# A change to a kernel

A Trainium2 kernel in raw Bass for eight cores. Each change is traced through the code before it is run; then its result is given, and at the end why.

## The inputs

The reference program's inputs, by name, type and shape, before any split over the cores:

~~~text
L0_attn_x: float32 [4, 512, 512]
L0_attn_Wqk_w: float32 [128, 512]
L0_attn_Wqk_b: float32 [128]
L0_attn_Wv_w: float32 [64, 512]
L0_attn_Wv_b: float32 [64]
L0_attn_Wo_w: float32 [512, 64]
L0_attn_Wo_b: float32 [512]
L0_ffn_base_W: float32 [512, 512]
L0_ffn_base_b: float32 [512]
L0_ffn_router_W: float32 [15, 512]
L0_ffn_router_b: float32 [15]
L0_ffn_A: float32 [8, 16, 512]
L0_ffn_B: float32 [8, 512, 16]
L0_ffn_expert_map: int32 [15]
L0_c: float32 [4, 512]
L0_wmod: float32 [512, 3072]
L1_attn_wq: float32 [512, 512]
L1_attn_wk: float32 [512, 128]
L1_attn_wv: float32 [512, 128]
L1_attn_wo: float32 [512, 512]
L1_ffn_W: float32 [512, 512]
L1_ffn_b: float32 [512]
L1_ffn_Wq: float32 [256, 512]
L1_ffn_Wk: float32 [256, 512]
L1_ffn_A: float32 [8, 16, 512]
L1_ffn_Bm: float32 [8, 512, 16]
L1_c: float32 [4, 512]
L1_wmod: float32 [512, 3072]
~~~

## The kernel

This version passes the check below. Parts that the changes do not touch are left out, as marked.

~~~python
import concourse.bass as bass
from concourse import mybir
from contextlib import ExitStack
F32 = mybir.dt.float32
F32R = mybir.dt.float32r
BF16 = mybir.dt.bfloat16
I32 = mybir.dt.int32
ALU = mybir.AluOpType
ACT = mybir.ActivationFunctionType
AX = mybir.AxisListType
CORES = 8
P = 128
D = 512
N = 512
TT = N // P
CH = D // P
OWN = P // 2
NQ = TT * OWN
UT = NQ // P
EPS = 1e-5
GATE_MIN = 0.25
NEG = -1e30
BIG = 3e38
# ... lines 24 to 30 stand in the diff
BLK = 32
STACK = 3 * BLK
JW = 4
HALF = P // 2
# ... lines 35 to 37 left out
PAD = VALS - HD0
# ... lines 39 to 46 left out
         [(2 * s + j, kt) for s in range(1, H0 // 2) for kt in range(TT) for j in range(2)]
PAIRS0 = [(s, kt) for s in range(H0 // 2) for kt in range(TT)]
# ... lines 49 to 61 stand in the diff
    def add(job, bank, reads=1):
        n, r = jobs.get(bank, 0), reads_done.get(bank, 0)
        table[job] = (bank, n, r, r + reads)
        jobs[bank], reads_done[bank] = n + 1, r + reads
    add("mod0.0", "A"), add("mod0.1", "T")
    for c, bank in enumerate(("X0", "X1", "X2", "K0")):
# ... lines 68 to 74 left out
    for _, what, *which in BETWEEN0:
        add(f"mx0.{which[0]}" if what == "mx" else f"{what}{which[0]}.{which[1]}", "T")
    add("pv0", "A", 2)
    for j, bank in enumerate(("K2", "K0")):
# ... lines 79 to 85 stand in the diff
        add(f"t1.{c}", bank)
    add("ar0.0", "X2", 2), add("ar0.1", "K2", 2)
# ... lines 88 to 94 stand in the diff
    add("sk1.0", "X0", 2), add("sq1.0.0", "X2"), add("sq1.0.1", "X1")
# ... lines 96 to 102 left out
        if what in ("mx", "sq"):
# ... lines 104 to 107 left out
        bank = ("A", "X2")[quad % 2]
# ... lines 109 to 112 left out
    for u, bank in enumerate(("X0", "X1")):
        add(f"nt1.3.{u}", bank, 2)
# ... lines 115 to 121 stand in the diff
    return table
def ahead0(unit):
# ... lines 124 to 126 left out
JOBS = job_table()
GATES = (2, 5)
# ... lines 129 to 131 left out
def build(nc, t):
    with ExitStack() as ctx:
        def sb(name, shape, dt=F32):
            return ctx.enter_context(nc.sbuf_tensor(name, shape, dt))
        def sem(name):
            return ctx.enter_context(nc.semaphore(name))
        x = sb("x", [P, TT, D])
        xq = sb("xq", [P, UT, D])
# ... lines 140 to 145 left out
        vals = sb("vals", [P, PAD + TT * KV * HALF])
# ... lines 147 to 153 stand in the diff
        wsum = sb("wsum", [P, 2, D])
        wqk0 = sb("wqk0", [P, CH, P])
# ... lines 156 to 161 left out
        wv1 = sb("wv1", [P, CH, P])
        wq1 = sb("wq1", [P, CH, D])
        wo1 = sb("wo1", [P, CH, D])
# ... lines 165 to 167 left out
        bv = sb("bv", [P, H0 * HD0])
        brout = sb("brout", [P, NMAP])
# ... lines 170 to 175 stand in the diff
        maskk_f = sb("maskk_f", [P, P])
        maskk = sb("maskk", [P, P], BF16)
# ... lines 178 to 184 stand in the diff
        c_in = sb("c_in", [P, 2 * CH])
        c_e = sb("c_e", [P, 2 * CH])
        silu = sb("silu", [P, 2 * CH])
        modc = sb("modc", [P, 2, 6, CH])
        gsign = sb("gsign", [P, D], BF16)
        gate = sb("gate", [P, 2, D])
# ... lines 191 to 214 left out
        qk_hi, qk_lo = hTR, hTL
# ... lines 216 to 221 stand in the diff
        ps = {k: ctx.enter_context(nc.psum_tensor(k, [P, 512], F32)) for k in BANKS}
# ... lines 223 to 231 stand in the diff
        s_rows = sem("max_rows_set")
# ... lines 233 to 238 stand in the diff
        s_bn, s_stats, s_var, s_rstd, s_xn = sem("bn"), sem("stats"), sem("vareps"), sem("rstd"), sem("xn")
        s_shift, s_xn_last = sem("norm_shift"), sem("xn_last")
        s_mhi, s_mlo = sem("max_high"), sem("max_low")
        s_pv = sem("values_done")
# ... lines 243 to 245 left out
        def bank(job):
            return ps[JOBS[job][0]]
        def free(eng, job):
            b, _, r, _ = JOBS[job]
            if r:
                eng.wait_ge(read[b], r)
        def filled(eng, job):
            b, n, _, _ = JOBS[job]
            eng.wait_ge(full[b], n + 1)
        def drained(eng, job, short=0):
            b, _, _, r = JOBS[job]
            eng.wait_ge(read[b], r - short)
        def fill(job):
            return full[JOBS[job][0]]
        def drain(job):
            return read[JOBS[job][0]]
# ... lines 262 to 276 left out
        def _(sp):
            def chunks(w):
                return w.rearrange("(c p) n -> p c n", p=P)
            def row_to_all(dst, v, s):
                sp.dma_start(dst, v.rearrange("(a n) -> a n", a=1).to_broadcast([P, v.shape[0]])).then_inc(s, 16)
# ... lines 282 to 293 stand in the diff
            sp.dma_start(consts[:, :], t["consts"]).then_inc(ld["consts"], 16)
            for q in range(TT):
                sp.dma_start(x[:, q, :], t["x"][q * P:(q + 1) * P, :]).then_inc(ld[f"x{q}"], 16)
            load_mod(0, 0)
# ... lines 298 to 318 stand in the diff
            sp.dma_start(wq1[:, :, :], chunks(t["wq1"])).then_inc(ld["kvq1"], 16)
            sp.dma_start(wv1[:, :, :], chunks(t["wv1"])).then_inc(ld["kvq1"], 16)
            wo_rows = t["wo1"].rearrange("(pr a half p) n -> pr p half a n", pr=2, a=2, half=2)
# ... lines 322 to 329 stand in the diff
            row_to_all(bias[:, :], t["b1"], ld["bias1"])
            filled(sp, "y1.3")
            sp.dma_start(wB[:, :], t["wB1"]).then_inc(ld["b1"], 16)
            for q in range(TT):
# ... lines 334 to 339 stand in the diff
            sp.dma_start(wA1[:, :, :], chunks(t["wA1"])).then_inc(ld["a1"], 16)
            for u in range(UT):
                parts = column_parts(u)
# ... lines 343 to 347 left out
        def _(gp):
# ... lines 349 to 355 left out
            gp.memset(ones[:, :], 1.0).then_inc(s_init, 1)
            gp.memset(pick[:, :, :].bitcast(F32), 0.0).then_inc(s_init, 1)
            gp.memset(mpad[:, :, :].bitcast(F32), 0.0).then_inc(s_init, 1)
            gp.memset(vals[:, :], 0.0).then_inc(s_init, 1)
# ... lines 360 to 365 stand in the diff
                gp.tensor_tensor(vareps[:, q:q + 1], mv[:, q, 1:2], epscol[:, :], ALU.add).then_inc(s_var, 1)
                gp.wait_ge(s_var, n + 1)
                gp.tensor_tensor(rstd[:, q:q + 1], vareps[:, q:q + 1], half[:, :], ALU.pow).then_inc(s_rstd, 1)
                if q == XN_TILES[p]:
# ... lines 370 to 387 stand in the diff
                gp.tensor_tensor(gbias[:, :], bias[:, :], gate[:, 1, :], ALU.mult).then_inc(s_bg, 1)
            def split(w, hi, lo, made, s_hi, s_lo):
                for c in range(CH):
                    gp.tensor_copy(hi[:, c, :], w[:, c, :]).then_inc(s_hi, 1)
                for c in range(CH):
                    gp.wait_ge(s_hi, made + c + 1)
                    gp.tensor_tensor(lo[:, c, :], w[:, c, :], hi[:, c, :].bitcast(F32), ALU.subtract).then_inc(s_lo, 1)
# ... lines 395 to 406 stand in the diff
            split(wbase, w_hi, w_lo, 0, s_whi, s_wlo)
# ... lines 408 to 417 left out
            gp.wait_ge(s_bg, 1)
            gp.wait_ge(s_xn, XN_AT[2])
            gp.wait_ge(s_xn_last, 1)
            for q in range(TT):
# ... lines 422 to 432 stand in the diff
            gp.wait_ge(s_wg, 2 * CH + 1)
            drained(gp, "y1.3")
            split(wbase, w_hi, w_lo, CH, s_whi, s_wlo)
            gp.wait_ge(ld["b1"], 16)
# ... lines 437 to 447 left out
            gp.wait_ge(s_bg, 2)
            for u in range(UT):
# ... lines 450 to 456 stand in the diff
            return modc[:, layer, kind, :], modc[:, layer, kind + 1, :]
        def scale_made(eng, p):
            for kind in (3 * (p % 2), 3 * (p % 2) + 1):
                drained(eng, f"mod{p // 2}.{kind}")
        @block.scalar
        def _(act):
            def modulation(layer, kind):
                job = f"mod{layer}.{kind}"
# ... lines 465 to 476 stand in the diff
                filled(act, f"t{p}.{c}")
                act.activation(hT[:, c, :], bank(f"t{p}.{c}")[:, :], ACT.Identity,
                               scale=scale[:, c:c + 1], bias=shift[:, c:c + 1]).then_inc(drain(f"t{p}.{c}"), 1)
# ... lines 480 to 492 left out
            def copy(dst, job, src):
                act.activation(dst, src, ACT.Copy).then_inc(drain(job), 1)
# ... lines 495 to 519 left out
            def maxima0(i):
# ... lines 521 to 524 left out
            for u in range(UNITS0):
                if u >= SLOTS:
# ... lines 527 to 537 stand in the diff
                copy(oT0[0:HALF, half], f"ob0.{j}", bank(f"ob0.{j}")[0:HALF, 0:N // 2])
            normalised(1, x)
            for c in (0, 2):
# ... lines 541 to 554 stand in the diff
                filled(act, f"q1.{i}")
                copy(qp_hi[:, 2 * i:2 * i + 2, :], f"q1.{i}", bank(f"q1.{i}")[:, :].rearrange("p (g n) -> p g n", g=2))
            def queries(g):
                if g % 2:
                    queries_high(g // 2)
            def key_stack1(layer, g):
                filled(act, f"sk1.{g}")
                key_stack(1, f"sk1.{g}", (2 * g, 2 * g + 1), head_rows1)
            def query_stack1(g, i):
# ... lines 564 to 575 left out
            def maxima1(g, pr):
# ... lines 577 to 579 left out
            def raw_sums(quad, parts=1):
                job, w = f"pv1.{quad}", N // parts
                filled(act, job)
# ... lines 583 to 589 stand in the diff
                     bank(job)[:, 0:blocks * P].rearrange("p (t a n) -> p t a n", t=blocks, a=2))
            maxima1(0, 0)
            for u in range(UNITS1):
# ... lines 593 to 600 left out
                filled(act, f"e1.{u}")
# ... lines 602 to 608 stand in the diff
# ... lines 609 to 612 left out
            def modulated3(c):
# ... lines 614 to 616 left out
# ... lines 617 to 626 stand in the diff
                filled(act, f"s{u}")
                copy(qs[:, u, :], f"s{u}", bank(f"s{u}")[:, 0:E * DK])
            act.wait_ge(s_lg, 2)
            act.activation(lg[:, 0:UT, 0:E], lg[:, 0:UT, 0:E], ACT.Exp, scale=float(DK) ** -0.5).then_inc(s_ex, 1)
# ... lines 631 to 633 left out
        def _(dve):
            steps = [0]
            def step(ins):
                ins.then_inc(s_step, 1)
                steps[0] += 1
                dve.wait_ge(s_step, steps[0])
# ... lines 640 to 666 left out
            def modulated(p, c, src, dst, job):
# ... lines 668 to 670 left out
                dve.tensor_scalar(dst, src, scale[:, c:c + 1], shift[:, c:c + 1], ALU.mult, ALU.add).then_inc(drain(job), 1)
            def maxima_split(n, buffer, m, heads, before):
                if before:
                    filled(dve, before)
# ... lines 675 to 701 stand in the diff
            dve.reciprocal(c_e[:, :], c_e[:, :]).then_inc(s_silu, 1)
            dve.wait_ge(s_silu, 2)
            dve.tensor_tensor(silu[:, :], c_in[:, :], c_e[:, :], ALU.mult).then_inc(s_silu, 1)
            dve.memset(fours[:, :], 4.0).then_inc(s_fours, 1)
            dve.memset(oT0[H0 * HD0:H0 * HD0 + 1, :], 1.0).then_inc(s_const, 1)
            dve.wait_ge(s_init, 8)
            for b in (0, 1, 4, 6):
# ... lines 709 to 715 stand in the diff
            filled(dve, "qk0")
            drained(dve, "qk0", 1)
            dve.scalar_tensor_tensor(out=part_lo, in0=bank("qk0")[:, :], scalar=bqk, in1=part_hi.bitcast(F32),
                                     op0=ALU.add, op1=ALU.subtract).then_inc(drain("qk0"), 1)
# ... lines 720 to 724 left out
            parts = [(layer, GATES[kind] if what == "gate" else kind, c)
                     for _, what, layer, kind in [job for job in BETWEEN0 if job[1] != "mx"] for c in range(CH)]
            for n in range(UNITS0):
# ... lines 728 to 730 left out
                dve.tensor_reduce(mcol[:, s % 2, k, qt:qt + 1], bank(job)[:, :], AX.X, ALU.max, negate=True)\
# ... lines 732 to 737 stand in the diff
                        .then_inc(drain("v0"), 1)
                if n == TT - 1 or n % (2 * TT) == 2 * TT - 1:
# ... lines 740 to 742 left out
                    if s == 0:
# ... lines 744 to 761 stand in the diff
                rec = srec[:, turn, 0:n].rearrange("p (b h) -> p b h", h=heads)
                filled(dve, job)
                dve.reciprocal(rec, src[:, :, heads:, 0]).then_inc(drain(job), 1)
                drained(dve, job, len(dsts))
                each = 2 * blocks // len(dsts)
                for i, dst in enumerate(dsts):
                    b = slice(i * each, (i + 1) * each)
                    dve.tensor_tensor(dst, src[:, b, 0:heads, :], rec[:, b, :, None].to_broadcast([P, each, heads, w]), ALU.mult)                        .then_inc(drain(job), 1)
            for j in range(2):
# ... lines 771 to 783 stand in the diff
                                  brout[:, None, :].to_broadcast([P, 2, NMAP]), ALU.add).then_inc(drain(f"ar0.{j}"), 1)
# ... lines 785 to 792 left out
            for q in range(TT):
                ins = dve.max(top[:, q, :], lg[:, q, 0:NMAP])
# ... lines 795 to 797 left out
            for q in range(TT):
                ins = dve.match_replace(out=rest[:, q, 0:NMAP], in_to_replace=top[:, q, :], in_values=lg[:, q, 0:NMAP],
# ... lines 800 to 805 stand in the diff
            for q in range(TT):
                ins = dve.scalar_tensor_tensor(out=hw[:, q, :].rearrange("p (e r) -> p e r", e=E),
                                               in0=ar[q // 2][:, q % 2, 0:E * R].rearrange("p (e r) -> p e r", e=E),
                                               scalar=lrec[:, q:q + 1], in1=wexp[:, q, :, None].to_broadcast([P, E, R]),
# ... lines 810 to 826 stand in the diff
                            bank("sq1.0.1")[0:STACK, :].rearrange("p (a t n) -> p t a n", a=2, t=TT)).then_inc(drain("sq1.0.1"), 1)
            def normalised1(quad, job, first, blocks):
                if quad == 2:
# ... lines 830 to 837 stand in the diff
# ... lines 838 to 850 left out
                if n % (nq // 2) == nq // 2 - 1:
                    drained(dve, f"x1.{n - 1}")
# ... lines 853 to 863 stand in the diff
            dve.wait_ge(ld["xq"], 32)
            norm(3, xq, [f"y2.{u}" for u in range(UT)])
# ... lines 866 to 889 left out
            for u in range(UT):
                dve.wait_ge(s_xb, TT + u + 1)
                filled(dve, f"y3.{u}")
                for part in column_parts(u):
                    dve.tensor_tensor(xq[:, u, part], xq[:, u, part], bank(f"y3.{u}")[:, part], ALU.add).then_inc(drain(f"y3.{u}"), 1)
        @block.tensor
        def _(pe):
# ... lines 897 to 911 stand in the diff
# ... lines 912 to 916 left out
            def keep_clock(job, products):
                free(pe, job)
                for _ in range(products):
                    pe.matmul(bank(job)[:, 0:P], ident[:, :], ident[:, :], start=True, stop=True)
# ... lines 921 to 928 stand in the diff
                        if q == 0:
                            free(pe, job)
# ... lines 931 to 936 stand in the diff
# ... lines 937 to 940 left out
            Q_HI, Q_LO, K_HI, K_LO = 0, 2, 4, 3
# ... lines 942 to 945 left out
            def key_stack(layer, s):
                job = f"sk{layer}.{s}"
                free(pe, job)
                first = H0 * HD0 if layer == 0 else 0
                stack(bank(job)[0:STACK, :], K_HI, K_LO, first + s * BLK, part_hi, part_lo).then_inc(fill(job), 1)
            def query_stack1(g, i):
# ... lines 952 to 983 left out
            def values0(p):
# ... lines 985 to 989 left out
                for j in range(2):
                    h = 2 * s + j
                    unit = ORDER0.index((h, kt))
                    drained(pe, f"e0.{unit}")
                    at = PAD + (kt * H0 + h) * HALF - s * HD0
                    mm = pe.matmul(bank("pv0")[j * HALF:(j + 1) * HALF, :], vals[:, at:at + HALF], slot(unit), start=(p == 0), stop=last)
                mm.then_inc(fill("pv0") if last else s_pv, 1)
            pe.wait_ge(s_init, 8)
# ... lines 998 to 1007 stand in the diff
                mm = pe.matmul(bank("qk0")[:, :], wqk0[:, c, :], hT[:, c, :], start=(c == 0), stop=(c == CH - 1))
            mm.then_inc(fill("qk0"), 1)
# ... lines 1010 to 1020 left out
            first = [("sq0.0", Q_HI, Q_LO, 0), ("sk0.0", K_HI, K_LO, H0 * HD0)]
# ... lines 1022 to 1049 left out
            for j in range(2):
# ... lines 1051 to 1057 stand in the diff
                free(pe, f"ob0.{j}")
# ... lines 1059 to 1075 left out
            def wide_low(dst, tokens, lo, wh, last):
                for c in range(CH):
# ... lines 1078 to 1084 stand in the diff
                if q % 2 == 0:
                    free(pe, job)
# ... lines 1087 to 1098 left out
            for q in range(TT):
                free(pe, f"y1.{q}")
                wide_high(bank(f"y1.{q}")[:, :], slice(q * P, (q + 1) * P), hTR, w_hi, w_lo)
# ... lines 1102 to 1109 stand in the diff
                    free(pe, "w1")
                    for at in range(TT):
                        mm = pe.transpose(bank("w1")[:, at * P:(at + 1) * P], hw[:, at, :], ident[:, :])
                    mm.then_inc(fill("w1"), 1)
                elif q == 2:
                    pe.wait_ge(s_wg, CH + 1)
                    drained(pe, "w1")
# ... lines 1117 to 1123 stand in the diff
            for c in range(CH):
# ... lines 1125 to 1177 left out
            def key_major1(n):
# ... lines 1179 to 1186 left out
                pe.matmul(dst[:, :, 0, :], identb[:, :], maskk[:, None, :].to_broadcast([P, n_pr, 2 * OWN]),
                          start=False, stop=True).then_inc(fill(job), 1)
            def values1(kh, kt):
                quad, j = kh // PER1, kh % PER1
# ... lines 1191 to 1197 stand in the diff
                    if block == kt:
                        drained(pe, f"e1.{kh * len(KM1) + n}")
                at = PAD + (kt * KV + kh) * HALF - j * HD1
# ... lines 1201 to 1205 left out
                if kt == TT - 1:
                    mm.then_inc(fill(job) if done else s_pv, 1)
            def raw_turned(job, short, raw_job, first, blocks):
# ... lines 1209 to 1215 stand in the diff
                for i in range(blocks):
                    mm = pe.transpose(bank(job)[:, i * P:(i + 1) * P], on[:, first + i, :], ident[:, :])
                mm.then_inc(fill(job), 1)
            for n in range(ahead1(-1)):
# ... lines 1220 to 1224 left out
                elif n in (4, 5):
# ... lines 1226 to 1232 stand in the diff
                    query_major1(n)
# ... lines 1234 to 1263 left out
                turned_back(f"ob1.1.{j}", j * TT // UT, TT // UT)
# ... lines 1265 to 1275 stand in the diff
                    if u == 0 and c < 2:
                        free(pe, job)
# ... lines 1278 to 1371 left out
~~~

## The check

Each version is built for the chip and then run in the instruction-level simulator with its race detector on. The run must end, and the outputs must be finite and agree with the reference within bounds. A version can fail by a data race, a semaphore race, a deadlock, NaN or inf, wrong values, a read of memory that it has not written, or a refusal by the build. The simulator fills memory that was never written with NaN and refuses most reads of bytes that still belong to an earlier tile.

## Change 1, to the kernel above

~~~diff
--- before.py
+++ after.py
@@ -24,7 +24,8 @@
 NMAP = 15
 E, R, DK = 8, 16, 32
 LORA_SCALE0 = 2.0
-RING = 2
+RING = 3
+CHUNKED = 2
 H0, HD0 = 8, 8
 KV, REP, HD1 = 8, 4, 16
 STEPS = 4
@@ -49,13 +50,17 @@
 PAIR_AT = {ORDER0.index((2 * s + 1, kt)): p for p, (s, kt) in enumerate(PAIRS0)}
 LAG = 2
 BETWEEN0 = [(3, "mx", 1), (6, "mx", 2), (7, "gate", 0, 0), (11, "gate", 0, 1), (14, "mx", 3), (15, "mod", 0, 3),
-            (19, "mod", 0, 4), (22, "mx", 4), (23, "mod", 1, 0)]
+            (19, "mod", 0, 4), (22, "mx", 4)]
+PART0 = 8
+GATE0 = {21: 0, 25: 1}
+GATE1 = {16: 0, 23: 1}
 NORM1 = {16: 0, 28: 1, 40: 2}
 RAW1 = {14: 0, 26: 1, 38: 2}
 BACK1 = 32
 UNITS1 = KV * len(KM1)
-BETWEEN1 = [(0, "q", 2), (1, "mx", 0, 1), (1, "q", 3), (4, "sk", 1, 2), (5, "sq", 2, 0), (6, "sq", 2, 1),
-            (8, "mx", 1, 0), (9, "sk", 1, 3), (10, "mx", 1, 1), (11, "sq", 3, 0), (12, "sq", 3, 1), (20, "mx", 2, 0), (22, "mx", 2, 1), (32, "mx", 3, 0), (34, "mx", 3, 1)]
+BETWEEN1 = [(0, "q", 2), (1, "mx", 0, 1), (1, "q", 3), (3, "gate", 1, 0), (4, "sk", 1, 2), (5, "sq", 2, 0), (6, "sq", 2, 1),
+            (7, "gate", 1, 1), (8, "mx", 1, 0), (9, "sk", 1, 3), (10, "mx", 1, 1), (11, "sq", 3, 0), (12, "sq", 3, 1), (20, "mx", 2, 0), (22, "mx", 2, 1), (32, "mx", 3, 0), (34, "mx", 3, 1),
+            (40, "mod", 1, 3), (45, "mod", 1, 4)]
 MOD_ORDER = [0, 1, 2, 5, 3, 4]
 def job_table():
     table, jobs, reads_done = {}, {}, {}
@@ -79,7 +84,7 @@
         add(f"nt0.{j}", bank, 3)
     for j, bank in enumerate(("X0", "K1")):
         add(f"ob0.{j}", bank)
-    add("mod1.1", "T"), add("gate1.0", "T")
+    add("mod1.0", "T"), add("mod1.1", "T")
     for q, bank in enumerate(("X1", "X2", "K2", "A")):
         add(f"y0.{q}", bank)
     for c, bank in enumerate(("X0", "K0", "K1", "X1")):
@@ -88,7 +93,6 @@
     for q, bank in enumerate(("A", "K1", "K0", "X0")):
         add(f"y1.{q}", bank)
     add("w1", "X1")
-    add("gate1.1", "T")
     for c, bank in enumerate(("X2", "K2", "X1", "A")):
         add(f"t2.{c}", bank)
     add("k1", "K1", 2), add("q1.0", "K0", 2), add("v1", "T")
@@ -115,7 +119,6 @@
     for u, bank in enumerate(("A", "K2")):
         add(f"ob1.1.{u}", bank)
     add("y2.0", "K0"), add("y2.1", "K1")
-    add("mod1.4", "T"), add("mod1.3", "T")
     add("t3.0", "K2", 2), add("t3.1", "A", 2)
     add("ar1", "X2"), add("s0", "T", 2), add("s1", "X0", 2)
     add("y3.0", "X1"), add("y3.1", "K0", 2), add("w3", "K1")
@@ -147,7 +150,6 @@
         strips = vals[:, PAD:].rearrange("p (t h w) -> p t h w", t=TT, h=KV)
         oT0 = sb("oT0", [H0 * HD0 + 1, N])
         oT1 = sb("oT1", [P, REP, NQ])
-        raw = sb("raw", [P, N])
         on = sb("on", [P, TT, P])
         srec = sb("srec", [P, 2, TT * 2 * PER1])
         wmod = sb("wmod", [P, RING, CH, D])
@@ -170,6 +172,7 @@
         emap = sb("emap", [P, NMAP], I32)
         emapf = sb("emapf", [P, NMAP])
         onehot = sb("onehot", [P, E, NMAP])
+        eids = sb("eids", [P, E])
         consts = sb("consts", [P, 9])
         head_rows0, head_rows1, max_rows, bqk = consts[:, 0:4], consts[:, 4:6], consts[:, 6:8], consts[:, 8:9]
         maskq = sb("maskq", [P, N])
@@ -178,7 +181,7 @@
         ident = sb("ident", [P, P])
         identb = sb("identb", [P, P], BF16)
         pick = sb("pick", [P, P // BLK, 7 * BLK], F32R)
-        ones = sb("ones", [P, P])
+        ones = sb("ones", [P, 1])
         fours = sb("fours", [P, P])
         epscol = sb("epscol", [P, 1])
         half = sb("half", [P, 1])
@@ -216,6 +219,7 @@
         QSf = QS[:, :, :, :, :].rearrange("p g r (u t) n -> p (g r u) (t n)", u=2)
         h3R, h3L = QSf[:, 0:CH, :], QSf[:, CH:2 * CH, :]
         wQK, wA1 = wq1, wk1
+        raw0, raw1 = [w[:, :, :].rearrange("p c n -> p (c n)") for w in (wqk0, wv1)]
         junk = [w[:, :, :].rearrange("p c n -> p (c n)") for w in (wqk0, war)]
         hw = oT1[:, 0:2, :].rearrange("p a (t n) -> p (a t) n", t=2)
         hwT = oT1[:, 2:4, :].rearrange("p a (t n) -> p (a t) n", t=2)
@@ -223,9 +227,9 @@
         full = {k: sem(f"full_{k}") for k in BANKS}
         read = {k: sem(f"read_{k}") for k in BANKS}
         ld = {k: sem(f"ld_{k}") for k in ("c", "x0", "x1", "x2", "x3", "consts", "qkv0", "wo0", "ffn0", "wbase",
-                                          "kvq1", "wo1", "w1", "wqk1", "a1", "b1", "bias1", "xq", "out")}
+                                          "kvq1", "wo1", "w1", "wqk1", "a1", "b1", "bias1", "xq", "out", "bv", "maps", "masks")}
         ld_mod = [sem(f"ld_mod{n}") for n in range(RING)]
-        ld_first = [[sem(f"ld_first{n}_{c}") for c in range(CH)] for n in range(RING)]
+        ld_first = [[sem(f"ld_first{n}_{c}") for c in range(CH)] for n in range(CHUNKED)]
         s_mstep, s_msum = sem("mod_step"), sem("mod_summed")
         s_init = sem("init")
         s_const = sem("const")
@@ -233,6 +237,7 @@
         s_silu_e, s_silu = sem("silu_e"), sem("silu")
         s_fours, s_gstep, s_gate = sem("fours_set"), sem("gate_step"), sem("gate_bounded")
         s_wog, s_wg, s_bg = sem("wo_gated"), sem("w_gated"), sem("bias_gated")
+        s_ident_bf, s_maskk, s_emap, s_onehot = sem("ident_bf16"), sem("maskk_bf16"), sem("map_cast"), sem("onehot")
         s_whi, s_wlo = sem("w_high"), sem("w_low")
         s_qkhi, s_qklo = sem("qk_high"), sem("qk_low")
         s_xb = sem("x_biased")
@@ -282,12 +287,15 @@
             def load_mod(layer, i):
                 n = 6 * layer + i
                 kind = MOD_ORDER[i]
-                if n < RING:
+                if n < CHUNKED:
                     for c in range(CH):
                         sp.dma_start(wmod[:, n, c, :], t["wmod0"][c * P:(c + 1) * P, kind * D:(kind + 1) * D])\
                             .then_inc(ld_first[n][c], 16)
                     return
-                sp.wait_ge(s_msum, n - RING + 1)
+                if n == RING:
+                    filled(sp, "mod0.0")
+                elif n > RING:
+                    sp.wait_ge(s_msum, n - RING)
                 sp.dma_start(wmod[:, n % RING, :, :], chunks(t[f"wmod{layer}"])[:, :, kind * D:(kind + 1) * D])\
                     .then_inc(ld_mod[n % RING], 16)
             sp.dma_start(c_in[:, :], t["c"]).then_inc(ld["c"], 16)
@@ -298,21 +306,21 @@
             load_mod(0, 1)
             sp.dma_start(wqk0[:, :, :], chunks(t["wqk0"])).then_inc(ld["qkv0"], 16)
             sp.dma_start(wv0[:, :, :], chunks(t["wv0"])).then_inc(ld["qkv0"], 16)
-            row_to_all(bv[:, :], t["bv0"], ld["qkv0"])
+            row_to_all(bv[:, :], t["bv0"], ld["bv"])
             load_mod(0, 2)
             sp.dma_start(wo0[:, :], t["wo0"]).then_inc(ld["wo0"], 16)
             load_mod(0, 3)
             sp.dma_start(wbase[:, :, :], chunks(t["wbase"])).then_inc(ld["wbase"], 16)
             load_mod(0, 4)
-            load_mod(0, 5)
             sp.dma_start(war[:, :, :], chunks(t["war"])).then_inc(ld["ffn0"], 16)
             sp.dma_start(wB[:, :], t["wB0"]).then_inc(ld["ffn0"], 16)
             row_to_all(bias[:, :], t["bbase"], ld["ffn0"])
             row_to_all(brout[:, :], t["brout"], ld["ffn0"])
-            row_to_all(emap[:, :], t["emap"], ld["ffn0"])
+            row_to_all(emap[:, :], t["emap"], ld["maps"])
             sp.wait_ge(s_init, 1)
-            sp.dma_start(maskq[:, N - P:N], t["maskq"]).then_inc(ld["consts"], 16)
-            sp.dma_start(maskk_f[:, :], t["maskk"]).then_inc(ld["consts"], 16)
+            sp.dma_start(maskq[:, N - P:N], t["maskq"]).then_inc(ld["masks"], 16)
+            sp.dma_start(maskk_f[:, :], t["maskk"]).then_inc(ld["masks"], 16)
+            load_mod(0, 5)
             for i in range(3):
                 load_mod(1, i)
             sp.dma_start(wk1[:, :, :], chunks(t["wk1"])).then_inc(ld["kvq1"], 16)
@@ -322,8 +330,8 @@
             for pr in range(2):
                 for half in range(2):
                     sp.dma_start(wo1[pr * HALF:(pr + 1) * HALF, 2 * half:2 * half + 2, :], wo_rows[pr, :, half]).then_inc(ld["wo1"], 16)
-            for i in range(3, 6):
-                load_mod(1, i)
+            load_mod(1, 3)
+            load_mod(1, 4)
             sp.wait_ge(s_wlo, CH)
             sp.dma_start(wbase[:, :, :], chunks(t["wW1"])).then_inc(ld["w1"], 16)
             sp.wait_ge(s_bg, 1)
@@ -334,6 +342,7 @@
                 drained(sp, f"y1.{q}")
             for odd in range(2):
                 sp.dma_start(xq[odd * OWN:(odd + 1) * OWN, :, :], x[0:OWN, odd::2, :]).then_inc(ld["xq"], 16)
+            load_mod(1, 5)
             filled(sp, "q1.1")
             sp.dma_start(wQK[:, :, :], chunks(t["wQK1"])).then_inc(ld["wqk1"], 16)
             filled(sp, "k1")
@@ -360,6 +369,8 @@
             gp.wait_ge(s_init, 9)
             gp.memset(strips[:, :, :, VALS:VALS + 1], float(H0 * HD0) ** 0.5).then_inc(s_init, 1)
             gp.memset(on[:, :, :], 0.0).then_inc(s_init, 1)
+            for e in range(E):
+                gp.memset(eids[:, e:e + 1], float(e)).then_inc(s_init, 1)
             def deviation(p, q):
                 n = LN_AT[p] + q
                 gp.wait_ge(s_stats, n + 1)
@@ -370,18 +381,6 @@
                     return
                 gp.wait_ge(s_rstd, n + 1)
                 gp.tensor_scalar(shifts[:, q:q + 1], mv[:, q, 0:1], rstd[:, q:q + 1], -1.0, ALU.mult, ALU.mult).then_inc(s_shift, 1)
-            def bounded_gate(layer, which):
-                job, n = f"gate{layer}.{which}", 2 * layer + which
-                g = gate[:, which, :]
-                drained(gp, job)
-                gp.tensor_scalar(gsign[:, :], g, 0.0, 0.5, ALU.is_ge, ALU.subtract).then_inc(s_gstep, 1)
-                gp.wait_ge(s_gstep, 3 * n + 1)
-                gp.tensor_tensor(g, g, gsign[:, :], ALU.mult).then_inc(s_gstep, 1)
-                gp.wait_ge(s_gstep, 3 * n + 2)
-                gp.tensor_scalar(g, g, 2 * GATE_MIN, None, ALU.max).then_inc(s_gstep, 1)
-                gp.wait_ge(s_gstep, 3 * n + 3)
-                gp.tensor_tensor(g, g, gsign[:, :], ALU.mult).then_inc(s_gate, 1)
-                gp.wait_ge(s_gate, n + 1)
             def gated(w, which, s):
                 gp.tensor_tensor(w, w, gate[0:w.shape[0], which, :], ALU.mult).then_inc(s, 1)
             def gated_bias():
@@ -395,12 +394,17 @@
             gp.wait_ge(s_init, 10)
             for q in range(TT):
                 deviation(0, q)
-            bounded_gate(0, 0)
+            gp.tensor_copy(identb[:, :], ident[:, :]).then_inc(s_ident_bf, 1)
+            gp.wait_ge(ld["maps"], 16)
+            gp.tensor_copy(emapf[:, :], emap[:, :]).then_inc(s_emap, 1)
+            gp.wait_ge(ld["masks"], 32)
+            gp.tensor_copy(maskk[:, :], maskk_f[:, :]).then_inc(s_maskk, 1)
+            gp.wait_ge(s_gate, 1)
             gp.wait_ge(ld["wo0"], 16)
             gated(wo0[:, :], 0, s_wog)
-            bounded_gate(0, 1)
+            gp.wait_ge(s_gate, 2)
             gp.wait_ge(ld["wbase"], 16)
-            gp.wait_ge(ld["ffn0"], 16 * 5)
+            gp.wait_ge(ld["ffn0"], 16 * 4)
             for c in range(CH):
                 gated(wbase[:, c, :], 1, s_wg)
             gp.wait_ge(s_wg, CH)
@@ -422,11 +426,11 @@
                 gp.tensor_tensor(x[:, q, :], x[:, q, :], gbias[:, :], ALU.add).then_inc(s_xb, 1)
             for q in range(TT):
                 deviation(2, q)
-            bounded_gate(1, 0)
-            bounded_gate(1, 1)
+            gp.wait_ge(s_gate, 3)
             gp.wait_ge(ld["wo1"], 16 * 4)
             for c in range(CH):
                 gated(wo1[:, c, :], 0, s_wog)
+            gp.wait_ge(s_gate, 4)
             gp.wait_ge(ld["w1"], 16)
             for c in range(CH):
                 gated(wbase[:, c, :], 1, s_wg)
@@ -450,7 +454,7 @@
                 gp.tensor_tensor(xq[:, u, :], xq[:, u, :], gbias[:, :], ALU.add).then_inc(s_xb, 1)
         def between(table, unit, modulation, gate_sum, maxima, queries=None, key_stack=None, query_stack=None):
             for at, what, *which in table:
-                if at == unit:
+                if at == unit and (what != "gate" or gate_sum):
                     {"mod": modulation, "gate": gate_sum, "mx": maxima, "q": queries, "sk": key_stack, "sq": query_stack}[what](*which)
         def modulated_scale(layer, p):
             kind = 3 * (p % 2)
@@ -465,12 +469,6 @@
                 filled(act, job)
                 act.activation(modc[:, layer, kind, :], bank(job)[:, 0:CH], ACT.Identity, bias=ones[:, 0:1] if kind % 3 else 0.0)\
                     .then_inc(drain(job), 1)
-            def gate_sum(layer, which):
-                job = f"gate{layer}.{which}"
-                filled(act, job)
-                if layer:
-                    act.wait_ge((s_wog, s_bg)[which], 1)
-                act.activation(gate[:, which, :], bank(job)[:, :], ACT.Copy).then_inc(drain(job), 1)
             def modulated(p, c):
                 shift, scale = modulated_scale(p // 2, p)
                 scale_made(act, p)
@@ -527,11 +525,11 @@
                     act.wait_ge(s_pv, freed0(u - SLOTS))
                 filled(act, f"e0.{u}")
                 act.activation(slot(u), bank(f"e0.{u}")[:, :], ACT.Exp).then_inc(drain(f"e0.{u}"), 1)
-                between(BETWEEN0, u, modulation, gate_sum, maxima0)
+                between(BETWEEN0, u, modulation, None, maxima0)
             filled(act, "pv0")
             for j in range(2):
                 half = slice(j * N // 2, (j + 1) * N // 2)
-                copy(raw[:, half], "pv0", bank("pv0")[:, half])
+                copy(raw0[:, half], "pv0", bank("pv0")[:, half])
             for j in range(2):
                 half = slice(j * N // 2, (j + 1) * N // 2)
                 filled(act, f"ob0.{j}")
@@ -541,14 +539,13 @@
                 modulated(1, c)
             act.wait_ge(s_lg, 1)
             act.activation(lg[:, :, 0:NMAP], lg[:, :, 0:NMAP], ACT.Exp).then_inc(s_ex, 1)
+            modulation(1, 0)
             modulation(1, 1)
             filled(act, "w1")
             copy(hwT[:, :, :].rearrange("p t n -> p (t n)"), "w1", bank("w1")[:, :])
-            gate_sum(1, 0)
             normalised(2, x)
             for c in (0, 2):
                 modulated(2, c)
-            gate_sum(1, 1)
             filled(act, "k1")
             copy(part_hi, "k1", bank("k1")[:, :])
             def queries_high(i):
@@ -583,7 +580,7 @@
                 if quad:
                     filled(act, f"nt1.{quad - 1}")
                 for i in range(parts):
-                    copy(raw[:, i * w:(i + 1) * w], job, bank(job)[:, i * w:(i + 1) * w])
+                    copy(raw1[:, i * w:(i + 1) * w], job, bank(job)[:, i * w:(i + 1) * w])
             def turned_back(half, job, first, blocks):
                 filled(act, job)
                 copy(oT1[:, 2 * half:2 * half + 2, first * OWN:(first + blocks) * OWN].rearrange("p a (t n) -> p t a n", t=blocks), job,
@@ -602,7 +599,7 @@
                 o, w = KOFF[kt] + pr * 2 * KW[kt], n_pr * 2 * KW[kt]
                 act.activation(PR[:, kh % 2, o:o + w], bank(f"e1.{u}")[:, 0:w], ACT.Exp, scale=HD1 ** -0.5)\
                     .then_inc(drain(f"e1.{u}"), 1)
-                between(BETWEEN1, u, modulation, gate_sum, maxima1, queries, key_stack1, query_stack1)
+                between(BETWEEN1, u, modulation, None, maxima1, queries, key_stack1, query_stack1)
                 if u in RAW1:
                     raw_sums(RAW1[u])
                 if u == BACK1 + 1:
@@ -617,10 +614,8 @@
                 filled(act, job)
                 act.activation(hT[:, c, 0:NQ], bank(job)[:, (c // 2) * NQ:(c // 2 + 1) * NQ], ACT.Identity,
                                scale=scale[:, c:c + 1], bias=shift[:, c:c + 1]).then_inc(drain(job), 1)
-            modulation(1, 4)
             act.wait_ge(ld["xq"], 32)
             normalised(3, xq)
-            modulation(1, 3)
             for c in (0, 2):
                 modulated3(c)
             for u in range(UT):
@@ -675,27 +670,41 @@
                 m = m.rearrange("p k j -> p j k")[:, :, heads]
                 v = mpad[:, buffer, STACK:STACK + TT * JW].rearrange("p (j i k) -> p j i k", i=2, k=2)
                 high, low = v[:, :, 0, heads], v[:, :, 1, heads]
-                dve.tensor_copy(high, m).then_inc(s_mhi, 1)
+                dve.tensor_tensor(high, m, m, ALU.max).then_inc(s_mhi, 1)
                 dve.wait_ge(s_mhi, n + 1)
                 dve.tensor_tensor(low, m, high.bitcast(F32), ALU.subtract).then_inc(s_mlo, 1)
             def mod_part(layer, kind, c):
                 n = 6 * layer + MOD_ORDER.index(kind)
-                if n < RING:
+                if n < CHUNKED:
                     dve.wait_ge(ld_first[n][c], 16)
                 elif c == 0:
-                    dve.wait_ge(ld_mod[n % RING], 16 * (n // RING))
+                    dve.wait_ge(ld_mod[n % RING], 16 * ((n - CHUNKED) // RING + 1))
                 w, f = wmod[:, n % RING, c, :], silu[:, layer * CH + c:layer * CH + c + 1]
                 if c == 0:
-                    if n >= 2:
+                    if n >= 3:
                         filled(dve, MOD_JOBS[n - 2])
                     dve.tensor_scalar(wsum[:, n % 2, :], w, f, None, ALU.mult).then_inc(s_mstep, 1)
                 else:
-                    dve.wait_ge(s_mstep, n * (CH - 1) + c)
+                    dve.wait_ge(s_mstep, (n - 1) * (CH - 1) + c)
                     dve.scalar_tensor_tensor(out=wsum[:, n % 2, :], in0=w, scalar=f, in1=wsum[:, n % 2, :], op0=ALU.mult,
                                              op1=ALU.add).then_inc(s_mstep if c < CH - 1 else s_msum, 1)
             def modulation(layer, kind):
                 for c in range(CH):
                     mod_part(layer, kind, c)
+            def bounded_gate(layer, which):
+                job, n = f"gate{layer}.{which}", 2 * layer + which
+                g = gate[:, which, :]
+                filled(dve, job)
+                if layer:
+                    dve.wait_ge((s_wog, s_bg)[which], 1)
+                if n:
+                    dve.wait_ge(s_gate, n)
+                dve.tensor_scalar(gsign[:, :], bank(job)[:, :], 0.0, 0.5, ALU.is_ge, ALU.subtract).then_inc(s_gstep, 1)
+                dve.wait_ge(s_gstep, n + 1)
+                dve.tensor_tensor(g, bank(job)[:, :], gsign[:, :], ALU.mult).then_inc(drain(job), 1)
+                drained(dve, job)
+                dve.scalar_tensor_tensor(out=g, in0=g, scalar=2 * GATE_MIN, in1=gsign[:, :], op0=ALU.max, op1=ALU.mult)\
+                    .then_inc(s_gate, 1)
             dve.wait_ge(s_silu_e, 1)
             dve.tensor_scalar(c_e[:, :], c_e[:, :], 1.0, None, ALU.add).then_inc(s_silu, 1)
             dve.wait_ge(s_silu, 1)
@@ -709,7 +718,6 @@
                 dve.tensor_copy(pick[:, :, b * BLK:(b + 1) * BLK], ident[:, :].rearrange("p (a n) -> p a n", n=BLK))\
                     .then_inc(s_const, 1)
             norm(0, x, None)
-            modulation(0, 0)
             modulation(0, 1)
             for c in (1, 3):
                 modulated(0, c, bank(f"t0.{c}")[:, :], hT[:, c, :], f"t0.{c}")
@@ -732,6 +740,7 @@
                     .then_inc(drain(job), 1)
                 if n == TT:
                     filled(dve, "v0")
+                    dve.wait_ge(ld["bv"], 16)
                     dve.wait_ge(s_init, 10)
                     dve.tensor_tensor(strips[:, :, :, 0:HD0], bank("v0")[:, 0:TT * H0 * HD0].rearrange("p (t h d) -> p t h d", t=TT, h=H0),
                                       bv[:, None, :].rearrange("p a (h d) -> p a h d", h=H0).to_broadcast([P, TT, H0, HD0]), ALU.add)\
@@ -744,18 +753,20 @@
                         maxima_split(k, 0, m, slice(k, k + 1), "mx0.0" if k else None)
                     else:
                         maxima_split(s + 1, s % 2, m, slice(0, 2), f"mx0.{s - 1}" if s >= 2 else None)
-                if n >= 12:
+                if n >= PART0 and parts:
                     mod_part(*parts.pop(0))
+                if n in GATE0:
+                    bounded_gate(0, GATE0[n])
             for part in parts:
                 mod_part(*part)
-            dve.wait_ge(ld["consts"], 16 * 3)
-            dve.tensor_copy(identb[:, :], ident[:, :]).then_inc(s_const, 1)
-            dve.tensor_copy(maskk[:, :], maskk_f[:, :]).then_inc(s_const, 1)
-            dve.wait_ge(ld["ffn0"], 16 * 5)
-            step(dve.tensor_copy(emapf[:, :], emap[:, :]))
-            for e in range(E):
-                ins = dve.tensor_scalar(onehot[:, e, :], emapf[:, :], float(e), LORA_SCALE0, ALU.is_equal, ALU.mult)
-            step(ins)
+            dve.wait_ge(s_emap, 1)
+            dve.wait_ge(s_init, 19)
+            dve.tensor_tensor(onehot[:, :, :], emapf[:, None, :].to_broadcast([P, E, NMAP]),
+                              eids[:, :, None].to_broadcast([P, E, NMAP]), ALU.is_equal).then_inc(s_onehot, 1)
+            dve.wait_ge(s_onehot, 1)
+            dve.tensor_tensor(onehot[:, :, :], onehot[:, :, :], onehot[:, :, :], ALU.add).then_inc(s_onehot, 1)
+            modulation(1, 0)
+            modulation(1, 1)
             def normalise(job, blocks, heads, dsts, turn):
                 n, w = 2 * blocks * heads, VALS // heads
                 src = bank(job)[:, 0:blocks * P].rearrange("p (b h d) -> p b h d", b=2 * blocks, d=w)
@@ -771,13 +782,13 @@
                 normalise(f"nt0.{j}", TT // 2, H0 // 2,
                           [on[:, 2 * j, i * HALF:(i + 1) * HALF].rearrange("p (s r d) -> p r s d", r=2, d=HD0) for i in range(2)], j)
             norm(1, x, [f"y0.{q}" for q in range(TT)])
-            modulation(1, 1)
             for c in (1, 3):
                 modulated(1, c, bank(f"t1.{c}")[:, :], hT[:, c, :], f"t1.{c}")
             for c in range(CH):
                 drained(dve, f"t1.{c}")
                 dve.tensor_copy(hTR[:, c, :], hT[:, c, :]).then_inc(s_hhi, 1)
             ar = [bank(f"ar0.{j}")[:, 0:2 * (E * R + NMAP)].rearrange("p (j n) -> p j n", j=2) for j in range(2)]
+            dve.wait_ge(ld["ffn0"], 16 * 4)
             for j in range(2):
                 filled(dve, f"ar0.{j}")
                 dve.tensor_tensor(lg[:, 2 * j:2 * j + 2, 0:NMAP], ar[j][:, :, E * R:],
@@ -800,6 +811,7 @@
                                         imm_value=0.0)
             step(ins)
             step(dve.tensor_tensor(sel[:, :, 0:NMAP], lg[:, :, 0:NMAP], rest[:, :, 0:NMAP], ALU.subtract))
+            dve.wait_ge(s_onehot, 2)
             step(dve.tensor_tensor(wsel[:, :, :, :], sel[:, :, None, 0:NMAP].to_broadcast([P, TT, E, NMAP]),
                                    onehot[:, None, :, :].to_broadcast([P, TT, E, NMAP]), ALU.mult))
             step(dve.tensor_reduce(wexp[:, :, :], wsel[:, :, :, :], AX.X, ALU.add))
@@ -810,17 +822,17 @@
                                                op0=ALU.mult, op1=ALU.mult)
                 if q % 2:
                     ins.then_inc(drain(f"ar0.{q // 2}"), 1)
-            modulation(1, 2)
-            modulation(1, 5)
             norm(2, x, [f"y1.{q}" for q in range(TT)])
             for c in (1, 3):
                 modulated(2, c, bank(f"t2.{c}")[:, :], hT[:, c, :], f"t2.{c}")
+            modulation(1, 2)
             def low_part(job, lo, hi):
                 filled(dve, job)
                 drained(dve, job, 1)
                 src = bank(job)[:, :] if job == "k1" else bank(job)[:, :].rearrange("p (g n) -> p g n", g=2)
                 dve.tensor_tensor(lo, src, hi.bitcast(F32), ALU.subtract).then_inc(drain(job), 1)
             low_part("k1", part_lo, part_hi)
+            modulation(1, 5)
             low_part("q1.0", qp_lo[:, 0:2, :], qp_hi[:, 0:2, :])
             filled(dve, "sq1.0.1")
             dve.tensor_copy(QS[0:STACK, 0, 1, :, :].rearrange("p t (a n) -> p t a n", a=2),
@@ -830,8 +842,8 @@
                     filled(dve, "ob1.0")
                 dst = on[:, first:first + blocks, :].rearrange("p t (r q h d) -> p (t r) q h d", r=2, q=2, d=HD1)
                 normalise(job, blocks, PER1, [dst[:, :, quad % 2]], (quad + first // 2) % 2)
-            parts = [(1, kind, c) for kind in (3, 4) for c in range(CH)]
             nq = len(QM1)
+            dve.wait_ge(ld["masks"], 32)
             for n in range(STEPS * nq):
                 g, (k, pr, ts) = n // nq, QM1[n % nq]
                 job = f"x1.{n}"
@@ -853,11 +865,13 @@
                     drained(dve, f"x1.{n}")
                     maxima_split(STEPS + 1 + 2 * g + pr, pr, mcol[:, g % 2, :, pr * TT:(pr + 1) * TT], slice(0, 2),
                                  f"mx1.{g - 1}.{pr}" if g else f"mx0.{STEPS - 1 + pr}")
-                if n >= 20 and parts:
-                    mod_part(*parts.pop(0))
+                if n in GATE1:
+                    bounded_gate(1, GATE1[n])
                 if n == 40:
                     normalised1(0, "nt1.0", 0, TT)
+            modulation(1, 3)
             normalised1(1, "nt1.1", 0, TT)
+            modulation(1, 4)
             normalised1(2, "nt1.2", 0, TT)
             for j in range(UT):
                 normalised1(3, f"nt1.3.{j}", j * TT // UT, TT // UT)
@@ -897,15 +911,27 @@
             def modulation(layer, kind):
                 job = f"mod{layer}.{kind}"
                 n = MOD_JOBS.index(job)
-                pe.wait_ge(s_msum, n + 1)
+                pe.wait_ge(s_msum, n)
                 free(pe, job)
                 for m in range(CH):
                     mm = pe.matmul(bank(job)[:, m:m + 1], wsum[:, n % 2, m * P:(m + 1) * P], ones[:, 0:1], start=True, stop=True)
                 mm.then_inc(fill(job), 1)
+            def direct(c):
+                job = "mod0.0"
+                if c == 0:
+                    pe.wait_ge(s_silu, 3)
+                    free(pe, job)
+                    pe.matmul(bank(job)[:, 0:CH], ident[:, :], maskq[:, 0:CH], start=True, stop=False)
+                pe.wait_ge(ld_first[0][c], 16)
+                for m in range(CH):
+                    mm = pe.matmul(bank(job)[:, m:m + 1], wmod[:, 0, c, m * P:(m + 1) * P], silu[:, c:c + 1],
+                                   start=False, stop=(c == CH - 1 and m == CH - 1))
+                if c == CH - 1:
+                    mm.then_inc(fill(job), 1)
             def gate_sum(layer, which):
                 job = f"gate{layer}.{which}"
                 n = MOD_JOBS.index(job)
-                pe.wait_ge(s_msum, n + 1)
+                pe.wait_ge(s_msum, n)
                 free(pe, job)
                 pe.matmul(bank(job)[:, :], fours[:, :], wsum[:, n % 2, :], start=True, stop=True).then_inc(fill(job), 1)
             IDLE = {0: ("v0", (0, 1, 1, 0)), 1: ("ar0.0", (3, 2, 2, 0)), 2: ("k1", (0, 0, 0, 3))}
@@ -921,8 +947,6 @@
             def turned(p):
                 for q in range(TT):
                     keep_clock(IDLE[p][0], IDLE[p][1][q])
-                    if p == 2 and q == 2:
-                        gate_sum(1, 1)
                     tile_normalised(p, q)
                     for c in range(CH):
                         job = f"t{p}.{c}"
@@ -931,6 +955,8 @@
                         mm = pe.transpose(bank(job)[:, q * P:(q + 1) * P], xn[:, q, c * P:(c + 1) * P], ident[:, :])
                         if q == TT - 1:
                             mm.then_inc(fill(job), 1)
+                    if p == 0 and q < TT - 1:
+                        direct(q)
             def stack_high(cols, at_hi, rows, hi):
                 pe.matmul(cols, pick[:, rows // BLK, at_hi * BLK:at_hi * BLK + STACK], hi, start=True, stop=False)
             def stack_low(cols, at_lo, rows, lo):
@@ -998,10 +1024,11 @@
             pe.wait_ge(s_fours, 1)
             keep_clock("v0", 12)
             turned(0)
-            modulation(0, 0)
+            direct(TT - 1)
+            keep_clock("v0", 4)
             modulation(0, 1)
-            keep_clock("v0", 5)
-            pe.wait_ge(ld["qkv0"], 16 * 3)
+            keep_clock("v0", 12)
+            pe.wait_ge(ld["qkv0"], 16 * 2)
             free(pe, "qk0")
             for c in range(CH):
                 drained(pe, f"t0.{c}")
@@ -1051,7 +1078,7 @@
                 drained(pe, "pv0", 1 - j)
                 free(pe, f"nt0.{j}")
                 for q in range(2):
-                    mm = pe.transpose(bank(f"nt0.{j}")[:, q * P:(q + 1) * P], raw[:, (2 * j + q) * P:(2 * j + q + 1) * P], ident[:, :])
+                    mm = pe.transpose(bank(f"nt0.{j}")[:, q * P:(q + 1) * P], raw0[:, (2 * j + q) * P:(2 * j + q + 1) * P], ident[:, :])
                 mm.then_inc(fill(f"nt0.{j}"), 1)
             for j in range(2):
                 drained(pe, f"nt0.{j}")
@@ -1078,7 +1105,7 @@
                     mm = pe.matmul(dst, lo[:, c, tokens], wh[:, c, :], start=False, stop=(last and c == CH - 1))
                 return mm
             turned(1)
-            pe.wait_ge(ld["ffn0"], 16 * 5)
+            pe.wait_ge(ld["ffn0"], 16 * 4)
             w = E * R + NMAP
             for q in range(TT):
                 job = f"ar0.{q // 2}"
@@ -1102,8 +1129,8 @@
                 if q == 0:
                     pe.wait_ge(s_hlo, CH)
                 wide_low(bank(f"y1.{q}")[:, :], slice(q * P, (q + 1) * P), hTL, w_hi, False)
-                if q == 0:
-                    modulation(1, 1)
+                if q < 2:
+                    modulation(1, q)
                 if q == 1:
                     for j in range(2):
                         drained(pe, f"ar0.{j}")
@@ -1117,7 +1144,6 @@
                     for at in range(3):
                         low_rank0(at)
             low_rank0(TT - 1)
-            gate_sum(1, 0)
             turned(2)
             pe.wait_ge(ld["kvq1"], 16 * 3)
             free(pe, "k1")
@@ -1191,7 +1217,7 @@
                 job = f"pv1.{quad}"
                 if kh == 0 and kt == 0:
                     drained(pe, "v1")
-                    pe.wait_ge(s_init, 12)
+                    pe.wait_ge(s_init, 20)
                 if j == 0 and kt == 0:
                     free(pe, job)
                 for n, (block, _, _) in enumerate(KM1):
@@ -1209,7 +1235,7 @@
                 drained(pe, raw_job, short)
                 free(pe, job)
                 for i in range(blocks):
-                    mm = pe.transpose(bank(job)[:, i * P:(i + 1) * P], raw[:, (first + i) * P:(first + i + 1) * P], ident[:, :])
+                    mm = pe.transpose(bank(job)[:, i * P:(i + 1) * P], raw1[:, (first + i) * P:(first + i + 1) * P], ident[:, :])
                 mm.then_inc(fill(job), 1)
             def turned_back(job, first, blocks):
                 free(pe, job)
@@ -1226,7 +1252,8 @@
                     query_stack1(1, n - 4)
                 if n == 7:
                     maxima_turned1(0, 0)
-            pe.wait_ge(s_const, 7)
+            pe.wait_ge(s_ident_bf, 1)
+            pe.wait_ge(s_maskk, 1)
             for u in range(UNITS1):
                 key_major1(u)
                 for n in range(ahead1(u - 1), ahead1(u)):
@@ -1265,11 +1292,8 @@
             for u in range(UT):
                 drained(pe, f"ob1.1.{u}")
                 projected(u, 1)
-            modulation(1, 4)
-            keep_clock("ar1", 2)
-            modulation(1, 3)
             for u in range(UT):
-                keep_clock("ar1", (2, 4)[u])
+                keep_clock("ar1", (8, 4)[u])
                 tile_normalised(3, u)
                 for c in range(CH):
                     job = f"t3.{c % 2}"
~~~

### Trace

1. Diff inventory, in order.
- Constants: RING 2→3, CHUNKED=2. BETWEEN0 loses mod1.0. PART0=8, GATE0={21:0, 25:1}, GATE1={16:0, 23:1}. BETWEEN1 gains gate1.0 and gate1.1 at units 3 and 7, and mod1.3 and mod1.4 at 40 and 45.
- Job table: mod1.0 and mod1.1 on T before the y0 jobs; the later gate and mod entries are dropped.
- SBUF: `raw` goes, raw0 aliases wqk0 and raw1 aliases wv1. wmod gains a slot; `eids` is added; `ones` becomes [P,1].
- Semaphores: ld bv, maps, masks; s_ident_bf, s_maskk, s_emap, s_onehot; a third ld_mod.
- SP: new load_mod waits and placement. GpSimd: eids memsets, the casts, bounded_gate removed.
- ACT: gate_sum removed, raw0/raw1, mod1.0 added, mod1.4/mod1.3 moved.
- DVE: mod_part renumbered, bounded_gate added, onehot in two ops, modulations moved.
- PE: direct(c) for mod0.0, `s_msum` waits n instead of n+1, moved gate sums, s_init 12→20.

2. wmod ring. `load_mod` waits `filled(sp, "mod0.0")` for n=3 and `s_msum >= n - RING` for n>3. Job 0 now bypasses `s_msum`, so a count of k means jobs 1..k are summed. n=4 waits 1 (slot 1, job 1); n=5 waits 2 (slot 2, job 2); n=11 waits 8 (slot 2, job 8). Arrival targets `16 * ((n - CHUNKED) // RING + 1)`: n=2→16, 3→16, 4→16, 5→32, 8→48, 11→64. Slot 2 holds loads 2, 5, 8, 11, so all agree, and each reload follows the use of the earlier one.

3. mod_part chain. Job n makes three `s_mstep` increments. `(n - 1) * (CH - 1) + c` gives 1, 2, 3 for n=1 and 4, 5, 6 for n=2, which matches. wsum has two slots, guarded by `if n >= 3: filled(dve, MOD_JOBS[n - 2])`; n=2 follows job 0, which no longer writes wsum, so skipping it is sound.

4. direct(). Could a clear of the bank lose sums? One `start=True` matmul of ident with `maskq[:, 0:CH]` covers the four columns, and every later one has `start=False`. The Trainium skill states on PSUM that the first-matmul flag clears the bits of the whole bank and that later writes accumulate where the bit is set; one clear per group is therefore right. mod0.0 is in A, the t0 transposes are in X0, X1, X2, K0. keep_clock("v0") already ran before mod0.0 and mod0.1 were filled, so v0 is in neither A nor T. The fill of maskq is on lines left out, so its zeros cannot be confirmed here.

5. Aliases. raw0 is written after `filled(act, "pv0")`; the qk0 matmuls that read wqk0 precede it on PE. raw1 is written after pv1, and v1 precedes that. The same page says matmuls start and complete in order, which closes both. ones[:, 0:1] fits the narrower tile.

6. Initial counts. strips is increment 10, `on` 11, eids 12 to 19; DVE waits 19 and PE 20 in place of 12. onehot is compared, then doubled after `s_onehot` 1, and read after 2. LORA_SCALE0 of 2 is preserved.

7. bounded_gate arithmetic: (4g ≥ 0) − 0.5, product, then max with 0.5 and times the sign, as before. The operands take one PSUM input each. `drained(dve, job)` stands between the second and third ops. The values are unchanged.

8. Bank T in layer 0. Every BETWEEN0 job goes to "T", in list order: mx0.1, mx0.2, gate0.0, gate0.1, mx0.3, mod0.3, mod0.4, mx0.4. PE's `gate_sum` runs `free(pe, job)`, so gate0.1 needs the read of gate0.0. ACT used to make that read as soon as gate0.0 was filled. Now the only increment for it is in `bounded_gate(0, 0)`, `.then_inc(drain(job), 1)`, issued on DVE at n=21.

9. What does DVE need before n=21? `parts` is gate kinds 2 and 5, then kinds 3 and 4, four chunks each. With `if n >= PART0 and parts: mod_part(*parts.pop(0))`:
- n=8..11: kind 2, job 2.
- n=12..15: kind 5, job 3.
- n=16..19: kind 3, job 4; at n=16 it waits for MOD_JOBS[2], gate0.0 filled. PE makes it at unit 7 with s_msum 2, reached at n=11.
- n=20: kind 4, chunk 0, job 5 (MOD_ORDER.index(4)=5). It waits `filled(dve, MOD_JOBS[3])`.

10. Is MOD_JOBS[3] gate0.1? Its definition is on a line left out, but `n = MOD_JOBS.index(job)` serves both as the `s_msum` target and the wsum slot, and the DVE numbering from MOD_ORDER gives kind 5, which GATES maps to gate 1, number 3. So DVE at n=20 waits for gate0.1 to be filled.

11. The loop: gate0.1 on PE waits on read[T], including gate0.0's read. That read is DVE's `bounded_gate(0, 0)` at n=21. DVE is stopped at n=20 in `filled(dve, "gate0.1")`. Could another increment satisfy read[T]? The counts r are exact cumulative reads; the T jobs after gate0.1 cannot be filled until PE passes it, and none before it has a spare read. No schedule breaks the cycle, and how far `ahead0` runs does not matter. In the old code the drain of gate0.0 was on ACT, so job 5's wait at n=24 could be met.

12. Remaining places, briefly. Layer 1: job 10 waits for gate1.0 after the x1 loop, past the gate at n=16, so the same shape is absent there. The banks of the new BETWEEN1 jobs are on lines left out. mod1.3 and mod1.4 have `s_msum` targets 10 and 11, produced after that loop. SBUF grows by about 5.5 KiB; the total cannot be formed.

13. Weighing: the ring, aliases and arithmetic hold on the printed lines. The cycle in steps 8 to 11 is met on every schedule, before any output is written: DVE waits at n=20 for gate0.1, and PE waits for the drain that DVE issues at n=21. The forecast is a deadlock.

Verdict before the run: it deadlocks (chance of passing: 4 in 100).

### Result

The version deadlocked.

~~~text
DeadlockException: Deadlock detected!
simulate(): machine quiescent with 21 timeline(s) still parked — deadlock:
  core 0 I-1672: parked on SemWait { wait: SyncWait { sync_type: semaphore, id: 114, ant_name: Some("read_T"), wait_mode: sem_ge_imm, wait_value: Some(7), wait_reg: None }, receive_overhead_ns: 29 }
  core 0 I-184: parked on SemWait { wait: SyncWait { sync_type: semaphore, id: 158, ant_name: Some("gate_bounded"), wait_mode: sem_ge_imm, wait_value: Some(1), wait_reg: None }, receive_overhead_ns: 8 }
  core 0 I-411: parked on SemWait { wait: SyncWait { sync_type: semaphore, id: 103, ant_name: Some("full_K0"), wait_mode: sem_ge_imm, wait_value: Some(7), wait_reg: None }, receive_overhead_ns: 8 }
  core 0 I-868: parked on SemWait { wait: SyncWait { sync_type: semaphore, id: 106, ant_name: Some("full_T"), wait_mode: sem_ge_imm, wait_value: Some(7), wait_reg: None }, receive_overhead_ns: 7 }
[cut]
~~~

## Trying a fix

Steps 8 to 11 found it: PE's `read_T` 7 and the `full_T` 7 wait fit `gate0.1`, Pool's `gate_bounded` 1 the missing `bounded_gate(0, 0)`. The list is cut. A repair must read each gate before later T work needs it; 25 is likewise later than n=23, which `mx0.3` needs.

~~~diff
--- before.py
+++ after.py
@@ -53,5 +53,5 @@
             (19, "mod", 0, 4), (22, "mx", 4)]
 PART0 = 8
-GATE0 = {21: 0, 25: 1}
+GATE0 = {17: 0, 21: 1}
 GATE1 = {16: 0, 23: 1}
 NORM1 = {16: 0, 28: 1, 40: 2}
~~~

At n=17 `gate0.0` is already filled, since n=16 waited for it, so its read precedes the wait at n=20. At n=21 `gate0.1` is filled likewise, and its read comes before the n=23 maxima that `mx0.3` needs. Neither move adds a count, space or an unmet wait. The risk is a fault hidden behind this one, mainly GATE1, whose bank assignments and `ahead1` are on left-out lines. Chance of passing: 82 in 100.

The patched version passed the check.

The run confirms that reading `gate0.0` at n=17 cures the deadlock; the change keeps its parts, and no chip ran it. That `gate0.1` had to move too is not shown. "25 is likewise later than n=23" does not by itself close a cycle: DVE passes n=25 if PE issues that unit before `mx0.3`, and `ahead0` is left out. The 25 to 21 half was not tested alone. The printed lines show no other place to mend.

## Why change 1 failed

The rule comes from the code: a read that the writer of a bank waits for must not stand behind a wait, on the same engine, for a job which that writer issues only after waiting for that read. Before the change ACT's `gate_sum` made the read of bank T as soon as the gate was filled, so no trip of DVE's loop had to come between the fill and the read. A chip would hang too, since these semaphore waits execute there.

The trace in hindsight. The forecast was right, and steps 8 to 11 decided it.

Step 7 has one false count, "The operands take one PSUM input each": the first two operations do, but the third reads `g` and `gsign`, both in SBUF, so it takes none. The verdict does not rest on it.

Step 10 rested on the left-out definition of MOD_JOBS; the results support the inference. Step 4's zeros in `maskq` and step 12's banks of the BETWEEN1 jobs stay unseen. The first run stopped before any output could be compared; the patched version ran to the end and passed, which speaks for both.

To carry over. When the read that frees a PSUM bank moves to an engine that also waits for jobs which the bank's writer issues only after waiting for that read, in that bank or another, tabulate by loop trip where the read is issued and where the first such wait falls; the read must come first.
